# A change to a kernel

A Trainium2 kernel in raw Bass for eight cores. Each change is traced through the code before it is run; then its result is given, and at the end why.

## The inputs

The reference program's inputs, by name, type and shape, before any split over the cores:

~~~text
x: float32 [32, 128, 128]
ctx_1024: float32 [32, 77, 128]
g_xattn: float32 [2]
g_ffn: float32 [2]
L0_xattn_Wq: float32 [128, 128]
L0_xattn_Wkv: float32 [128, 256]
L0_xattn_Wo: float32 [128, 128]
L0_xattn_bo: float32 [128]
L0_ffn_W_enc: float32 [128, 256]
L0_ffn_b_enc: float32 [256]
L0_ffn_W_s2c: float32 [256, 64]
L0_ffn_b_s2c: float32 [64]
L0_ffn_Wr: float32 [64, 8]
L0_ffn_br: float32 [8]
L0_ffn_W1: float32 [8, 64, 128]
L0_ffn_b1: float32 [8, 128]
L0_ffn_W2: float32 [8, 128, 64]
L0_ffn_b2: float32 [8, 64]
L0_ffn_W_c2s: float32 [64, 256]
L0_ffn_b_c2s: float32 [256]
L0_ffn_W_dec: float32 [256, 128]
L0_ffn_b_dec: float32 [128]
L0_ffn_ln_g: float32 [128]
L0_ffn_ln_b: float32 [128]
L1_xattn_Wq: float32 [128, 128]
L1_xattn_bq: float32 [128]
L1_xattn_Wk: float32 [128, 128]
L1_xattn_bk: float32 [128]
L1_xattn_Wv: float32 [128, 128]
L1_xattn_bv: float32 [128]
L1_ffn_Wg: float32 [8, 128]
L1_ffn_routing_bias: float32 [8]
L1_ffn_W1: float32 [8, 341, 128]
L1_ffn_W2: float32 [8, 341, 128]
L1_ffn_W3: float32 [8, 128, 341]
L1_ffn_Ws1: float32 [341, 128]
L1_ffn_Ws2: float32 [341, 128]
L1_ffn_Ws3: float32 [128, 341]
~~~

## The kernel

This version passes the check below. Parts that the changes do not touch are left out, as marked.

~~~python
from contextlib import ExitStack
import numpy as np
import concourse.bass as bass
from concourse import mybir
CORES = 8
BATCHES, T, S, D = 32, 128, 77, 128
B = BATCHES // CORES
NB = 2
G = B // NB
GT = NB * T
AT, AS = B * T, B * S
HEADS = 16
# ... lines 13 to 17 left out
VP = 3 * (HD + 1)
E0, K0, M0, EH0, H0 = 8, 2, 64, 128, 256
E1, K1, H1 = 8, 4, D * 2 * 4 // 3
CH = -(-(E1 + 1) * H1 // 128)
W1C = CH * 128
GATED = -(-E1 * H1 // 128)
ORDER = [*range(GATED, CH), *range(GATED), *range(CH)]
EPS = 1e-5
ALU = mybir.AluOpType
ACT = mybir.ActivationFunctionType
AX = mybir.AxisListType
F32 = mybir.dt.float32
F32R = mybir.dt.float32r
BF16 = mybir.dt.bfloat16
F16 = mybir.dt.float16
def _columns(parts):
    at, n = {}, 0
    for name, width in parts:
        at[name] = (n, n + width)
        n += width
    return at, n
CC, NC_COLS = _columns((("ident", 128), ("cosq", T), ("sinq", T), ("cosk", S), ("sink", S), ("mask", NQ),
                        ("tri", E0 * E0)))
WA, NA_COLS = _columns((("q", D), ("qp", D), ("k", D), ("kp", D), ("v", D), ("o", D)))
WS, NS_COLS = _columns((("w1", E0 * EH0), ("w2", E0 * 2 * M0), ("c2s", H0), ("b2", 2 * M0)))
# ... lines 43 to 54 stand in the diff
class Signal:
    def __init__(self, sem, per):
        self.sem, self.per = sem, per
    def upto(self, g, k=None):
        return g * self.per + (self.per if k is None else k)
class Norm:
    def __init__(self, signal, sb, name, groups, n, tile, *stages):
        self.n, self.tile = n, tile
        self.stats = sb(f"{name}_stats", [128, groups * n, 6])
        self.mv = sb(f"{name}_mv", [128, groups * n, 2])
        self.work = sb(f"{name}_work", [128, 3, groups * n])
        self.steps = signal(f"{name}_steps", 2 * n + 2)
        self.rows, self.turned, self.full, self.high, self.low = (
            signal(f"{name}_{stage}", n if stage == "rows" else 1) if stage in stages else None
            for stage in ("rows", "turned", "full", "high", "low"))
    def mean(self, g, t):
        return self.mv[:, g * self.n + t, 0:1]
    def inverse(self, g, t):
        return self.work[:, 2, g * self.n + t:g * self.n + t + 1]
    def vector_stat(self, nc, g, t):
        nc.vector.bn_stats(self.stats[:, g * self.n + t, :], self.tile(g, t)).then_inc(self.steps.sem, 1)
    def vector_moment(self, nc, dve, g, t):
        dve.wait_ge(self.steps.sem, self.steps.upto(g, t + 1))
        nc.vector.bn_aggr(self.mv[:, g * self.n + t, :], self.stats[:, g * self.n + t, :]).then_inc(self.steps.sem, 1)
    def vector_moments(self, nc, dve, g):
# ... lines 80 to 90 left out
    def vector_rows(self, nc, dve, g, out):
        dve.wait_ge(self.steps.sem, self.steps.upto(g))
        for t in range(self.n):
            nc.vector.tensor_scalar(out[:, t, :], self.tile(g, t), self.mean(g, t), self.inverse(g, t),
                                    ALU.subtract, ALU.mult).then_inc(self.rows.sem, 1)
# ... lines 96 to 100 left out
    def scalar_full(self, nc, act, g, bank, out):
        act.wait_ge(self.turned.sem, self.turned.upto(g))
        nc.scalar.copy(out, bank[:, 0:self.n * T]).then_inc(self.full.sem, 1)
    def scalar_high(self, nc, act, g, bank, high):
        act.wait_ge(self.turned.sem, self.turned.upto(g))
        nc.scalar.copy(high, bank[:, 0:self.n * T]).then_inc(self.high.sem, 1)
    def vector_low(self, nc, dve, g, bank, high, low):
        dve.wait_ge(self.high.sem, self.high.upto(g))
        nc.vector.tensor_tensor(low, bank[:, 0:self.n * T], high.bitcast(F32), ALU.subtract).then_inc(self.low.sem, 1)
# ... lines 110 to 119 left out
        last = nc.vector.tensor_scalar(v, t, -0.5, 0.5, ALU.mult, ALU.add)
    elif step == "invert":
        last = nc.vector.reciprocal(v, v)
    elif step == "less":
        last = nc.vector.tensor_scalar(t, v, -1.0, None, ALU.add)
    else:
        last = nc.vector.tensor_tensor(t, t, t, ALU.mult)
    last.then_inc(unfold.sem, 1)
class Router:
# ... lines 129 to 159 left out
    def vector_shift(self, nc, dve, g):
# ... lines 161 to 167 left out
        nc.vector.tensor_tensor(self.d[:, :, :], self.lg[:, :, :], self.wide(self.top), ALU.subtract)\
            .then_inc(self.steps.sem, 1)
    def scalar_exp(self, nc, act, g):
        act.wait_ge(self.steps.sem, self.steps.upto(g, 2))
        if self.by_tanh:
            nc.scalar.activation(self.ex[:, :, :], self.d[:, :, :], ACT.Tanh, scale=TANH_SCALE).then_inc(self.exp.sem, 1)
# ... lines 174 to 178 left out
    def vector_step(self, nc, dve, g, i):
# ... lines 180 to 215 left out
        else:
            n = self.n
            dve.wait_ge(self.steps.sem, self.steps.upto(g, 8))
            nc.vector.tensor_tensor(self.parts[:, :, n:n + E0].bitcast(F32R), self.d[:, :, :], self.parts[:, :, 0:E0],
                                    ALU.subtract).then_inc(self.steps.sem, 1)
# ... lines 221 to 225 left out
    def scalar_keep(self, nc, act, g, bank, out):
        act.wait_ge(self.turned.sem, self.turned.upto(g))
        nc.scalar.copy(out, bank[:, 0:GT]).then_inc(self.ready.sem, 1)
def split_product(nc, out, w_high, w_low, m_high, m_low, start, stop):
    nc.tensor.matmul(out, w_low, m_high, start=start, stop=False)
    nc.tensor.matmul(out, w_high, m_low, start=False, stop=False)
    return nc.tensor.matmul(out, w_high, m_high, start=False, stop=stop)
TURN_LAG = 2
TAIL = 5
ROUTER_STEPS = {21: (0, 6), 22: (6, 10), 23: (10, 13)}
DOWN_LAG = 3
def build(nc, x_d, ctxt_d, gates_d, wa_d, rows_d, const_d, ws_d, wf_d, wl_d, sel0_d, sel1_d, w1_d, w2_d, w3_d, out_d):
    with ExitStack() as ctx:
        def sb(name, shape, dt=F32):
            return ctx.enter_context(nc.sbuf_tensor(name, shape, dt))
        def signal(name, per=1):
            return Signal(ctx.enter_context(nc.semaphore(name)), per)
        x = sb("x", [T, B, D])
        ctxt = sb("ctxt", [D, AS])
        const = sb("const", [128, NC_COLS])
        g_raw = sb("g_raw", [128, 4])
        tg = sb("tg", [128, 4])
        rows_in = sb("rows_in", [128, 2 * D])
        one_row = sb("one_row", [128, T])
        wf = sb("wf", [128, NF_COLS])
        wl = sb("wl", [128, NL_COLS])
# ... lines 252 to 257 stand in the diff
        exponent = sb("exponent", [128, B])
        sel0 = sb("sel0", [128, E0 * 128], F32R)
        banks = [ctx.enter_context(nc.psum_tensor(f"bank_{n}", [128, 512], F32)) for n in range(8)]
        def cc(name):
            a, b = CC[name]
            return const[:, a:b]
        def wcol(name, i=0, n=None, rows=128):
            a, b = WF[name]
            return wf[0:rows, a:b] if n is None else wf[0:rows, a + i * n:a + (i + 1) * n]
        def lcol(name):
            a, b = WL[name]
            return wl[:, a:b]
        def ws_parts(name, i, n=128):
            a = WK[name][0] + i * n
            return wsh[:, a:a + n], wsl[:, a:a + n]
        ident = cc("ident")
        const_in, x_in, wa_in, ctx_in = (signal(f"{n}_in", 16) for n in ("const", "x", "wa", "ctx"))
# ... lines 275 to 281 stand in the diff
        gate_tanh = signal("gate_tanh")
        zeroed = signal("zeroed")
        exponent_set = signal("exponent_set")
        sel0_zeroed, parts_zeroed, sel1_zeroed, rows_zeroed = (
            signal("sel0_zeroed"), signal("parts_zeroed", 2), signal("sel1_zeroed"), signal("rows_zeroed", 2))
        idle_ready = signal("idle_ready")
        half_b = sb("half_b", [128, 4])
        gl = sb("gl", [128, 2, D])
        f_xn = sb("f_xn", [T, G, NB, D])
        f_xt = sb("f_xt", [D, G, GT])
        te, tm = sb("te", [128, 2, GT]), sb("tm", [128, 2, GT])
        half_w = sb("half_w", [128, 2 * 2 * M0 + 2 * D])
        ones = sb("ones", [128, 128])
        idle = sb("idle", [128, 512], BF16)
        c_bias, dec_row = sb("c_bias", [128, 1]), sb("dec_row", [128, D])
# ... lines 297 to 303 stand in the diff
        d_norm = Norm(signal, sb, "d_norm", G, NB, lambda g, t: bank_dec[g][:, t * D:(t + 1) * D])
        router0 = Router(signal, sb, "router0", K0, cc("tri"), ident, 0, False)
        halves, gl_ready = signal("halves", 2), signal("gl_ready")
        bias_made, bias_ready = signal("bias_made"), signal("bias_ready", 2)
        enc_made, enc_tanh = signal("enc_made"), signal("enc_tanh", 2)
# ... lines 309 to 315 stand in the diff
        top, tot = sb("top", [T, NB]), sb("tot", [T, NB])
        xh1, xl1 = sb("xh1", [D, G, GT], F32R), sb("xl1", [D, G, GT], F32R)
        gt1 = sb("gt1", [128, G, GT], F32R)
        a_norm = Norm(signal, sb, "a_norm", G, NB, lambda g, t: x[:, g * NB + t, :], "rows", "turned", "full")
        b_norm = Norm(signal, sb, "b_norm", G, NB, lambda g, t: x[:, g * NB + t, :], "rows", "turned", "full", "high",
                      "low")
        router1 = Router(signal, sb, "router1", K1, cc("tri"), ident, 1, True)
        small_ready = signal("small_ready", 4)
        k1_made, k1_ready, v1_made, v1_ready = (signal(n) for n in ("k1_made", "k1_ready", "v1_made", "v1_ready"))
        q1_made, q1_ready, s_made, s_top, ss1_ready, ex1_ready, ex1_tanh = (
            signal(n) for n in ("q1_made", "q1_ready", "s_made", "s_top", "ss1_ready", "ex1_ready", "ex1_tanh"))
        ex1_halved, ex1_inverse, ex1_unfold = (signal(n) for n in ("ex1_halved", "ex1_inverse", "ex1_unfold"))
        tot_steps, p_turned, pt_ready, o_made, a_bias = (
            signal("tot_steps", 3), signal("p_turned"), signal("pt_ready"), signal("o_made"), signal("a_bias"))
        a_done, l1_made = signal("a_done", NB), signal("l1_made")
        h1_made, h2_made, gate_made, si_ready, ab_ready, ag_ready, down_made = (
            signal(n, CH) for n in ("h1_made", "h2_made", "gate_made", "si_ready", "ab_ready", "ag_ready", "down_made"))
        w3_in = [signal(f"w3_in_{i}", 16) for i in range(PARTS)]
        od_ready, od_turned, x_out, stored = signal("od_ready"), signal("od_turned"), signal("x_out"), signal("stored", 16)
        a0_norm = Norm(signal, sb, "a0_norm", 1, B, lambda g, t: x[:, t, :], "rows")
        x_turned, xt_ready = signal("x_turned"), signal("xt_ready")
        k_made, kcs, kf_ready, kb_ready = signal("k_made", 2), signal("kcs", 2), signal("kf_ready"), signal("kb_ready", NQ - 1)
        kb_last = signal("kb_last")
        v_made, v_part, v_rest, v_third = signal("v_made"), signal("v_part", 2), signal("v_rest"), signal("v_third")
        q_made, qcs = signal("q_made", 2), signal("qcs", 2)
# ... lines 341 to 349 left out
        with ExitStack() as a0:
            def sb0(name, shape, dt=F32):
                return a0.enter_context(nc.sbuf_tensor("a0_" + name, shape, dt))
# ... lines 353 to 355 left out
            qc = sb0("qc", [D, AT])
            qz = sb0("qz", [D, QUADS, AT])
            kc, ks, kf = (sb0(n, [D, AS]) for n in ("kc", "ks", "kf"))
            kb = sb0("kb", [D, NQ, B, S])
            vr1 = sb0("vr1", [S, AT])
            vx = sb0("vx", [S, B, HEADS, VP], BF16)
            mx = sb0("mx", [T, 2, NQ])
            ss = sb0("ss", [T, 3, NQ, S])
            p32 = sb0("p32", [S, 2, NQ * T])
            p1, p2 = sb0("p1", [S, 4, NQ * T], F16), sb0("p2", [S, 4, NQ * T], F16)
            rec = sb0("rec", [T, 2, HEADS])
            on = sb0("on", [T, 2, HEADS, HD])
            ot = sb0("ot", [D, 2, T])
        with ExitStack() as l1:
            def sb1(name, shape, dt=F32):
                return l1.enter_context(nc.sbuf_tensor("l1_" + name, shape, dt))
            w3 = sb1("w3", [128, W1C])
            sel1 = sb1("sel1", [128, W1C], F32R)
            od = sb1("od", [D, GT])
            a_xn, b_xn = sb1("a_xn", [T, NB, D]), sb1("b_xn", [T, NB, D])
            a_xt = sb1("a_xt", [D, GT])
            qt, x32 = sb1("qt", [D, GT]), sb1("x32", [D, GT])
            ss1, ex1 = sb1("ss1", [T, NB, S]), sb1("ex1", [T, NB, S])
            pt = sb1("pt", [S, GT])
        high_of = {"ws": wsh, "w1": w1h, "w2": w2h}
# ... lines 381 to 387 stand in the diff
        bank_h1, bank_h2, bank_gate, bank_d = banks[0:2], banks[2:4], banks[4], banks[5:7]
        heads = "s (b h c) -> s b h c"
        vx_parts = vx.rearrange("s b h (n c) -> s b h n c", n=3)
        def half(tile, g):
            return tile[:, g * GT:(g + 1) * GT]
        def sums():
            return bank_w[:, T + D:T + D + HEADS * (HD + 1)].rearrange("t (h c) -> t h c", h=HEADS)
        def is_gated(n):
            return ORDER[n] < GATED
        def wait_chunk(engine, n):
            if is_gated(n):
                engine.wait_ge(ag_ready.sem, gate_count(n))
            else:
                engine.wait_ge(ab_ready.sem, n + 1)
        def xh_of(g):
            return x[:, g * NB:(g + 1) * NB, :]
        def piece(tile_of, i):
            name, a, b, to = PIECES[i]
            return tile_of[name][:, to:to + b - a]
        def came(i):
            _, a, b, _ = PIECES[i]
            return ring[:, i % RING, 0:b - a]
        def after_attention0(engine):
            engine.wait_ge(w_done.sem, B)
            engine.wait_ge(x_done.sem, B)
            engine.wait_ge(p2_ready.sem, UNITS)
            engine.wait_ge(ot_ready.sem, B)
        def load_columns(engine, first, last, done):
            a, b = WA[first][0], WA[last][1]
            engine.dma_start(wa[:, a:b], wa_d[:, a:b]).then_inc(done.sem, 16)
        with nc.Block() as block:
            @block.sync
            def _(sp_):
                def load_piece(i):
                    name, a, b, _ = PIECES[i]
                    of = {"ws": ws_d, "w1": w1_d, "w2": w2_d}[name]
                    if i >= RING:
                        sp_.wait_ge(piece_low.sem, i - RING + 1)
                    sp_.dma_start(came(i), of[:, a:b]).then_inc(piece_in[i % RING].sem, 16)
                sp_.dma_start(x[:, :, :], x_d.rearrange("b t d -> t b d")).then_inc(x_in.sem, 16)
                sp_.dma_start(ctxt[:, :], ctxt_d).then_inc(ctx_in.sem, 16)
                load_columns(sp_, "k", "kp", wk_in)
                sp_.dma_start(const[:, :], const_d).then_inc(const_in.sem, 16)
                load_columns(sp_, "q", "qp", wq_in)
                load_columns(sp_, "v", "o", wa_in)
                sp_.wait_ge(wq_in.sem, 16)
                sp_.dma_start(wf[:, :], wf_d).then_inc(wf_in.sem, 16)
                sp_.dma_start(wl[:, :], wl_d).then_inc(wl_in.sem, 16)
                sp_.dma_start(g_raw[:, :], gates_d).then_inc(small_in.sem, 16)
                sp_.wait_ge(rows_zeroed.sem, 2)
                sp_.dma_start(rows_in[0:1, :], rows_d).then_inc(small_in.sem, 16)
# ... lines 439 to 444 stand in the diff
                for i in PART_ORDER:
                    own = slice(i * W1C // PARTS, (i + 1) * W1C // PARTS)
                    sp_.dma_start(w3[:, own], w3_d[:, own]).then_inc(w3_in[i].sem, 16)
                for g in range(G):
                    sp_.wait_ge(x_out.sem, g + 1)
                    sp_.dma_start(out_d[g * NB:(g + 1) * NB].rearrange("b t d -> t b d"), xh_of(g))\
                        .then_inc(stored.sem, 16)
                sp_.wait_ge(stored.sem, 16 * G)
            @block.gpsimd
            def _(pool):
                def second_part(u):
                    pool.wait_ge(p1_ready.sem, u + 1)
                    if u >= 4:
                        pool.wait_ge(pv_done.sem, u - 3)
                    nc.gpsimd.tensor_tensor(p2[:, u % 4, :], p32[:, u % 2, :], p1[:, u % 4, :], ALU.subtract)\
                        .then_inc(p2_ready.sem, 1)
                def piece_low_(i):
                    pool.wait_ge(piece_high.sem, i + 1)
                    nc.gpsimd.tensor_tensor(piece(low_of, i), came(i), piece(high_of, i).bitcast(F32), ALU.subtract)\
                        .then_inc(piece_low.sem, 1)
                def ffn_bias(g):
                    pool.wait_ge(gl_ready.sem, 1)
                    pool.wait_ge(f_norm.rows.sem, f_norm.rows.upto(g))
                    nc.gpsimd.tensor_tensor(xh_of(g), xh_of(g), gl[:, 1:2, :].to_broadcast([T, NB, D]), ALU.add)\
                        .then_inc(f_bias.sem, 1)
# ... lines 470 to 493 left out
                nc.gpsimd.tensor_tensor(vx_parts[:, :, :, 2, 0:HD], vr1.rearrange(heads, b=B, h=HEADS),
                                        vx_parts[:, :, :, 1, 0:HD], ALU.subtract).then_inc(v_third.sem, 1)
# ... lines 496 to 533 left out
            def _(act):
# ... lines 535 to 542 left out
                def turned(b):
                    act.wait_ge(on_turned.sem, b + 1)
                    nc.scalar.copy(ot[:, b % 2, :], bank_w[:, 0:T]).then_inc(ot_ready.sem, 1)
                def piece_high_(i):
                    act.wait_ge(piece_in[i % RING].sem, 16 * (i // RING + 1))
                    nc.scalar.copy(piece(high_of, i), came(i)).then_inc(piece_high.sem, 1)
                def front_turned(g):
                    f_norm.scalar_full(nc, act, g, bank_f[g], f_xt[:, g, :])
                def front_tanh(g):
# ... lines 552 to 555 left out
                        act.wait_ge(c_made.sem, g)
                    for i in range(2):
                        nc.scalar.activation(te[:, i, :], bank_f[g][:, i * GT:(i + 1) * GT], ACT.Tanh,
                                             bias=half_b[:, i:i + 1], scale=0.5).then_inc(enc_tanh.sem, 1)
                def front_input(g):
                    act.wait_ge(c_made.sem, g + 1)
                    if g == 0:
                        act.wait_ge(bias_ready.sem, 2)
                    if g:
                        act.wait_ge(l_made.sem, g)
                        act.wait_ge(c_ready.sem, g)
                    nc.scalar.activation(c32[:, :], bank_f[g][:, 0:GT], ACT.Identity, bias=c_bias[:, :])\
                        .then_inc(c_full.sem, 1)
                def front_high(g):
                    act.wait_ge(c_made.sem, g + 1)
                    nc.scalar.activation(cs[:, g, :], bank_f[g][:, 0:GT], ACT.Identity, bias=c_bias[:, :])\
                        .then_inc(c_high.sem, 1)
                def front_keep(g):
                    router0.scalar_keep(nc, act, g, bank_f[g], gt0[:, g, :])
                def relu(n):
                    act.wait_ge(z_made.sem, n + 1)
                    if n >= 2:
                        act.wait_ge(hp_ready.sem, n - 1)
                    nc.scalar.activation(r[:, n % 2, :], bank_z[n % 2][:, 0:GT], ACT.Relu, bias=wcol("b1", n % E0, 1))\
                        .then_inc(r_ready.sem, 1)
# ... lines 581 to 594 stand in the diff
                        act.wait_ge(q1_made.sem, g)
                    a_norm.scalar_full(nc, act, g, bank_p, a_xt[:, :])
                def a_queries(g):
                    act.wait_ge(q1_made.sem, g + 1)
                    if g == 0:
                        act.wait_ge(small_ready.sem, 4)
                    if g:
                        act.wait_ge(s_made.sem, g)
                    nc.scalar.activation(qt[:, :], bank_p[:, 0:GT], ACT.Identity, bias=bqs[:, :], scale=D ** -0.5)\
                        .then_inc(q1_ready.sem, 1)
                def a_exps(g):
                    act.wait_ge(ss1_ready.sem, g + 1)
                    if g:
                        act.wait_ge(p_turned.sem, g)
                        act.wait_ge(tot_steps.sem, tot_steps.upto(g - 1, 1))
                    if g:
                        nc.scalar.activation(ex1[:, :, :], ss1[:, :, :], ACT.Tanh, scale=TANH_SCALE)\
                            .then_inc(ex1_tanh.sem, 1)
                    else:
                        nc.scalar.activation(ex1[:, :, :], ss1[:, :, :], ACT.Exp).then_inc(ex1_ready.sem, 1)
                def a_turned(g):
                    act.wait_ge(p_turned.sem, g + 1)
                    if g:
                        act.wait_ge(o_made.sem, g)
                    nc.scalar.copy(pt[:, :], bank_r[0:S, 0:GT]).then_inc(pt_ready.sem, 1)
# ... lines 620 to 631 left out
                def output(g):
# ... lines 633 to 635 left out
                    nc.scalar.copy(od[:, :], bank_d[g][:, 0:GT]).then_inc(od_ready.sem, 1)
                def queries_turned(g):
                    act.wait_ge(x_turned.sem, g + 1)
                    nc.scalar.copy(half(xt, g), [bank_m, bank_t[0]][g][:, 0:GT])\
# ... lines 640 to 649 left out
                nc.scalar.copy(vx_parts[:, :, :, 0, 0:HD], bank_w[0:S, :].rearrange(heads, b=B, h=HEADS))\
                    .then_inc(v_part.sem, 1)
                act.wait_ge(v_rest.sem, 1)
                nc.scalar.copy(vx_parts[:, :, :, 1, 0:HD], vr1.rearrange(heads, b=B, h=HEADS)).then_inc(v_part.sem, 1)
                for u in range(UNITS):
                    exps(u)
                    if u == 2:
                        act.wait_ge(small_in.sem, 32)
                        nc.scalar.activation(tg[:, :], g_raw[:, :], ACT.Tanh).then_inc(gate_tanh.sem, 1)
# ... lines 659 to 667 left out
                    if u == 6:
# ... lines 669 to 671 left out
                        nc.scalar.copy(dec_row[:, :], bank_m[:, 2:2 + D]).then_inc(bias_ready.sem, 1)
# ... lines 673 to 681 left out
                nc.scalar.copy(v1[:, :], bank_s[1][0:S, :]).then_inc(v1_ready.sem, 1)
# ... lines 683 to 748 left out
            def _(dve):
# ... lines 750 to 761 left out
                def shift(u):
# ... lines 763 to 765 left out
                    nc.vector.tensor_tensor(ss[:, u % 3, :, :], scores_of(u),
                                            mx[:, u % 2, :].rearrange("t (j o) -> t j o", o=1).to_broadcast([T, NQ, S]),
                                            ALU.subtract).then_inc(ss_ready.sem, 1)
# ... lines 769 to 778 left out
                        dve.wait_ge(on_turned.sem, b - 1)
                    nc.vector.tensor_tensor(on[:, b % 2, :, :], sums()[:, :, 0:HD],
                                            rec[:, b % 2, :].rearrange("t (h o) -> t h o", o=1)
                                            .to_broadcast([T, HEADS, HD]), ALU.mult).then_inc(on_ready.sem, 1)
                def residual0(b):
                    dve.wait_ge(w_done.sem, b + 1)
                    nc.vector.scalar_tensor_tensor(out=x[:, b, :], in0=bank_w[:, T:T + D], scalar=tg[:, 0:1],
                                                   in1=x[:, b, :], op0=ALU.mult, op1=ALU.add).then_inc(x_done.sem, 1)
                def front_norm(g):
                    dve.wait_ge(x_done.sem, NB * (g + 1))
                    f_norm.vector_moments(nc, dve, g)
                def front_rows(g):
                    f_norm.vector_rows(nc, dve, g, f_xn[:, g, :, :])
                def front_input_low(g):
                    dve.wait_ge(c_full.sem, g + 1)
                    dve.wait_ge(c_high.sem, g + 1)
                    low = cs[M0:128, g, :]
                    nc.vector.tensor_tensor(low, c32[M0:128, :], low.bitcast(F32), ALU.subtract).then_inc(c_ready.sem, 1)
                def front_logits(g):
                    dve.wait_ge(l_made.sem, g + 1)
                    router0.vector_logits(nc, dve, g, bank_f[g], wcol("br"))
                    router0.vector_shift(nc, dve, g)
                def gated0(n):
                    dve.wait_ge(r_ready.sem, n + 1)
                    dve.wait_ge(g_made.sem, n + 1)
                    if n >= 3:
# ... lines 805 to 814 stand in the diff
                        dve.wait_ge(f_done.sem, f_done.upto(g - 1))
                    dve.wait_ge(d_norm.steps.sem, d_norm.steps.upto(g, NB + t + 1))
                    nc.vector.scalar_tensor_tensor(out=dn[:, t, :], in0=bank_dec[g][:, t * D:(t + 1) * D],
                                                   scalar=d_norm.mean(g, t), in1=gl[:, 0, :], op0=ALU.subtract,
                                                   op1=ALU.mult).then_inc(dn_ready.sem, 1)
                def tail_add(g):
                    dve.wait_ge(d_norm.steps.sem, d_norm.steps.upto(g))
                    dve.wait_ge(dn_ready.sem, dn_ready.upto(g))
                    dve.wait_ge(f_bias.sem, g + 1)
                    for t in range(NB):
                        nc.vector.scalar_tensor_tensor(out=x[:, g * NB + t, :], in0=dn[:, t, :],
                                                       scalar=d_norm.inverse(g, t), in1=x[:, g * NB + t, :],
                                                       op0=ALU.mult, op1=ALU.add).then_inc(f_done.sem, 1)
                def a_norm_(g):
                    dve.wait_ge(f_done.sem, f_done.upto(g))
                    a_norm.vector_moments(nc, dve, g)
                def a_rows(g):
                    if g:
                        dve.wait_ge(a_norm.turned.sem, g)
                    a_norm.vector_rows(nc, dve, g, a_xn[:, :, :])
                def a_shift(g):
                    scores = bank_p[:, 0:NB * S].rearrange("t (b s) -> t b s", b=NB)
                    dve.wait_ge(s_made.sem, g + 1)
                    nc.vector.tensor_reduce(top[:, :], scores, AX.X, ALU.max).then_inc(s_top.sem, 1)
                    dve.wait_ge(s_top.sem, g + 1)
                    if g:
                        dve.wait_ge(ex1_ready.sem, g)
                    nc.vector.tensor_tensor(ss1[:, :, :], scores,
                                            top.rearrange("t (b o) -> t b o", o=1).to_broadcast([T, NB, S]),
                                            ALU.subtract).then_inc(ss1_ready.sem, 1)
# ... lines 845 to 915 left out
                def rows0(t):
                    nc.vector.tensor_scalar(xn[:, t, :], x[:, t, :], a0_norm.mean(0, t), a0_norm.inverse(0, t),
                                            ALU.subtract, ALU.mult).then_inc(a0_norm.rows.sem, 1)
# ... lines 919 to 955 left out
                for u in range(UNITS):
# ... lines 957 to 960 left out
                    if u == 0:
                        dve.wait_ge(v_part.sem, 1)
                        nc.vector.tensor_tensor(vr1.rearrange(heads, b=B, h=HEADS),
                                                bank_w[0:S, :].rearrange(heads, b=B, h=HEADS),
                                                vx_parts[:, :, :, 0, 0:HD], ALU.subtract).then_inc(v_rest.sem, 1)
# ... lines 966 to 972 left out
                        if u // QUADS == 2:
                            dve.wait_ge(gate_tanh.sem, 1)
                        residual0(u // QUADS - 2)
                        if u // QUADS == 3:
                            front_norm(0)
                    if u == 2 * QUADS + 1:
                        dve.wait_ge(wl_in.sem, 16)
                        dve.wait_ge(parts_zeroed.sem, 2)
                        nc.vector.memset(router1.parts[:, :, E1:E1 + 1], 1.0).then_inc(small_ready.sem, 1)
                        nc.vector.memset(router1.parts[:, :, 2 * E1 + 1:2 * E1 + 2], 0.0).then_inc(small_ready.sem, 1)
                        nc.vector.tensor_scalar(bqs[:, :], lcol("bq"), D ** -0.5, None, ALU.mult)\
                            .then_inc(small_ready.sem, 1)
                        dve.wait_ge(gate_tanh.sem, 1)
                        nc.vector.tensor_scalar(bvt[:, :], lcol("bv"), tg[:, 1:2], None, ALU.mult)\
                            .then_inc(small_ready.sem, 1)
                front_rows(0)
                output(B - 2)
                residual0(B - 2)
                output(B - 1)
                front_logits(0)
                front_input_low(0)
                router0.vector_gates(nc, dve, 0)
                residual0(B - 1)
                front_norm(1)
                for e in range(E0):
# ... lines 998 to 1004 stand in the diff
                    tail_centre(0, t)
                tail_add(0)
                a_norm_(0)
                front_input_low(1)
                front_logits(1)
                after_attention0(dve)
                a_rows(0)
                router0.vector_gates(nc, dve, 1)
                a_shift(0)
                gated0(E0)
                a_totals(0)
                gated0(E0 + 1)
                gated0(E0 + 2)
                a_residual(0)
                b_norm_(0)
                gated0(E0 + 3)
                gated0(E0 + 4)
                b_rows(0)
# ... lines 1023 to 1029 stand in the diff
                    if 2 <= n < G * CH - 1:
                        gated1(n - 2)
                    if n == 11:
                        a_invert(1)
                    router_steps = router1.plan[slice(*ROUTER_STEPS.get(n, (0, 0)))]
                    for k in router_steps[:1]:
                        router1.vector_step(nc, dve, 1, k)
                    product(n)
                    if n == G * CH - 2:
                        gated1(n - 1)
                    if n == 0:
                        for k in router1.plan[1:6]:
                            router1.vector_step(nc, dve, 0, k)
                    if n == 1:
                        for k in router1.plan[6:]:
                            router1.vector_step(nc, dve, 0, k)
                    if n == 2:
                        dve.wait_ge(d_made.sem, G)
                        d_norm.vector_moments(nc, dve, 1)
                        for t in range(NB):
                            tail_centre(1, t)
                    if n == 3:
                        tail_add(1)
                        a_norm_(1)
                    if n == 6:
                        a_rows(1)
# ... lines 1056 to 1080 left out
            def _(pe):
                def keep_warm(bank, n):
                    for _ in range(n):
                        nc.tensor.matmul(bank[:, :], idle[:, 0:128], idle[:, :], start=True, stop=True)
# ... lines 1085 to 1180 left out
                def hidden(n):
# ... lines 1182 to 1191 left out
                    high, low = ws_parts("w1", e)
                    nc.tensor.matmul(bank_z[n % 2][:, 0:GT], low, cs[:, g, :], start=True, stop=False)
                    nc.tensor.matmul(bank_z[n % 2][:, 0:GT], high, cs[:, g, :], start=False, stop=True)\
                        .then_inc(z_made.sem, 1)
                def spread_gate0(n):
                    g, e = divmod(n, E0)
                    if n == 0:
                        pe.wait_ge(sel0_in.sem, 16)
                    if e == 0:
                        pe.wait_ge(router0.ready.sem, g + 1)
                    if n >= 2:
                        pe.wait_ge(hp_ready.sem, n - 1)
                    nc.tensor.matmul(bank_g[n % 2][:, 0:GT], sel0[:, e * 128:(e + 1) * 128], gt0[:, g, :], start=True,
                                     stop=True).then_inc(g_made.sem, 1)
                def expert_out(n):
                    g, e = divmod(n, E0)
                    if e == 0:
                        if g == 0:
                            pe.wait_ge(piece_low.sem, small)
                            pe.wait_ge(we2_in.sem, 16)
                        if g:
                            pe.wait_ge(ys_ready.sem, g)
                        high, low = ws_parts("b2", 0)
                        nc.tensor.matmul(bank_y[:, 0:GT], low, gt0[:, g, :], start=True, stop=False)
                        nc.tensor.matmul(bank_y[:, 0:GT], high, gt0[:, g, :], start=False, stop=False)
                    pe.wait_ge(hp_ready.sem, n + 1)
                    nc.tensor.matmul(bank_y[:, 0:GT], we2[:, e * 2 * M0:(e + 1) * 2 * M0], hp[:, n % 3, :], start=False,
# ... lines 1219 to 1229 stand in the diff
                    else:
                        pe.wait_ge(router1.logits.sem, 1)
                    for t in range(NB):
                        nc.tensor.matmul(bank_dec[g][:, t * D:(t + 1) * D], one_row[:, :], dec_row[:, :], start=t == 0,
                                         stop=False, skip_group_check=True)
                def tail_decode(g):
                    for i in range(2):
                        pe.wait_ge(m_tanh.sem, m_tanh.upto(g, i + 1))
                        for t in range(NB):
                            last = nc.tensor.matmul(bank_dec[g][:, t * D:(t + 1) * D], tm[:, i, t * T:(t + 1) * T],
                                                    half_weights("dec", i), start=False, stop=i == 1 and t == NB - 1,
                                                    skip_group_check=True)
                    last.then_inc(d_made.sem, 1)
                def a_turn(g):
                    pe.wait_ge(dn_ready.sem, dn_ready.upto(g))
                    a_norm.tensor_turn(nc, pe, g, bank_p, a_xn, ident)
                def a_queries(g):
                    pe.wait_ge(a_norm.full.sem, g + 1)
                    nc.tensor.matmul(bank_p[:, 0:GT], lcol("q"), a_xt[:, :], start=True, stop=True)\
                        .then_inc(q1_made.sem, 1)
                def a_scores(g):
                    pe.wait_ge(q1_ready.sem, g + 1)
                    if g:
                        pe.wait_ge(router1.logits.sem, g)
                    for t in range(NB):
# ... lines 1255 to 1285 left out
                def b_gates(g):
                    pe.wait_ge(b_norm.low.sem, g + 1)
                    router1.tensor_turn(nc, pe, g, bank_r)
                def w_of(high, low, c):
                    return high[:, c * 128:(c + 1) * 128], low[:, c * 128:(c + 1) * 128]
                def up(n):
                    g, c = n // CH, ORDER[n]
                    if n % CH == 0:
                        pe.wait_ge(b_norm.low.sem, g + 1)
# ... lines 1295 to 1312 left out
                def spread_gate1(n):
# ... lines 1314 to 1316 left out
                    if c == 0:
                        if g == 0:
                            pe.wait_ge(sel1_in.sem, 16)
                            pe.wait_ge(ys_ready.sem, G)
# ... lines 1321 to 1344 left out
                keep_warm(bank_t[1], 12)
# ... lines 1346 to 1363 left out
                keep_warm(bank_t[1], 2)
# ... lines 1365 to 1373 left out
                keep_warm(bank_t[1], 2)
# ... lines 1375 to 1394 left out
                keep_warm(bank_s[1], 1)
# ... lines 1396 to 1400 left out
                weigh(UNITS - 2)
                front_input(0)
                weigh(UNITS - 1)
                values()
                front_logits(0)
                out_turn(B - 1)
                hidden(0)
                keep_warm(bank_t[0], 2)
                out_project(B - 1)
                hidden(1)
                keep_warm(bank_t[0], 4)
                front_gates(0)
                keep_warm(bank_t[0], 1)
                spread_gate0(0)
                spread_gate0(1)
                for e in range(2, E0):
                    if e == 4:
                        front_turn(1)
                    if e == 6:
                        front_encode(1)
                    hidden(e)
                    spread_gate0(e)
                    expert_out(e - 2)
                for n in range(E0 - 2, E0):
                    expert_out(n)
# ... lines 1426 to 1432 stand in the diff
                hidden(E0)
                hidden(E0 + 1)
                a_turn(0)
                keep_warm(bank_y, 1)
                a_queries(0)
                keep_warm(bank_y, 2)
                a_scores(0)
                front_gates(1)
                keep_warm(bank_y, 1)
                for e in range(2):
                    spread_gate0(E0 + e)
                for e in range(2, E0):
                    hidden(E0 + e)
                    spread_gate0(E0 + e)
                    if e == 3:
                        a_turn_weights(0)
                    expert_out(E0 + e - 2)
                    if e == 4:
                        a_attend(0)
                b_turn(0)
                for n in range(E0 - 2, E0):
                    expert_out(E0 + n)
                b_logits(0)
                tail_spikes(1)
                for n in range(G * CH):
# ... lines 1458 to 1525 left out
def _weights(i):
# ... lines 1527 to 1532 left out
    ws = _pack(WS, NS_COLS, {
        "w1": twice(np.transpose(i["L0_ffn_W1"], (1, 0, 2)).reshape(M0, E0 * EH0), 0),
        "w2": twice(np.transpose(i["L0_ffn_W2"], (1, 0, 2)), 2),
        "c2s": twice(i["L0_ffn_W_c2s"], 0), "b2": twice(twice(i["L0_ffn_b2"], 1), 0)})
    wf = _pack(WF, NF_COLS, {
        "enc": i["L0_ffn_W_enc"],
        "s2c": twice(i["L0_ffn_W_s2c"].reshape(2, 128, M0).transpose(1, 0, 2), 2), "wr": i["L0_ffn_Wr"],
# ... lines 1540 to 1548 left out
    w1, w2 = np.zeros((128, W1C), np.float32), np.zeros((128, W1C), np.float32)
    w1[:, :n] = np.concatenate([i["L1_ffn_W1"].reshape(-1, D), i["L1_ffn_Ws1"]]).T
# ... lines 1551 to 1553 left out
    return {
# ... lines 1555 to 1557 left out
        "wf": wf, "wl": wl, "sel0": sel0, "sel1": sel1, "w1": w1, "w2": w2,
# ... lines 1559 to 1565 left out
    for core in range(CORES):
# ... lines 1567 to 1575 left out
~~~

## The check

Each version is built for the chip and then run in the instruction-level simulator with its race detector on. The run must end, and the outputs must be finite and agree with the reference within bounds. A version can fail by a data race, a semaphore race, a deadlock, NaN or inf, wrong values, a read of memory that it has not written, or a refusal by the build. The simulator fills memory that was never written with NaN and refuses most reads of bytes that still belong to an earlier tile. The race detector takes semaphore waits and drains, with what follows from them, as order. Queue order serves between TensorE's matmuls and transposes, except in the row-tile case below; on another engine it does not order a compute instruction's write after an earlier compute instruction's read, whatever the distance. It also counts as data races, when nothing orders them, two engines on one PSUM bank and 32-partition quadrant, reads included; two matmuls from different row tiles of one tiling mode into one bank and quadrant; and two Pool instructions in which different Q7 cores both read or both write the same 16 partitions, the cores being counted from each operand's start partition. A wait on an engine's compute instruction covers its earlier compute instructions. Most reads of SBUF or PSUM bytes last written under another tensor's name are refused, padding included.

## Change 1, to the kernel above

~~~diff
--- before.py
+++ after.py
@@ -43,12 +43,12 @@
 WF, NF_COLS = _columns((("enc", H0), ("s2c", 2 * 2 * M0), ("dec", 2 * D), ("wr", E0), ("b_enc", 2), ("b_c2s", 2), ("b_s2c", 1),
                         ("b1", E0), ("br", E0), ("ln_g", D), ("ln_b", D)))
 WL, NL_COLS = _columns((("q", D), ("k", D), ("v", D), ("bq", 1), ("bk", 1), ("bv", D), ("wg", E1), ("rb", E1)))
-WK, NK_COLS = _columns((("w1", E0 * EH0), ("c2s", H0), ("b2", 2 * M0)))
+WK, NK_COLS = _columns((("w1", E0 * EH0), ("b2", 2 * M0)))
 RING = 8
 PARTS = 4
 PART_ORDER = (PARTS - 1, *range(PARTS - 1))
 SMALL = [("ws", at[0], at[1], to) for at, to in (
-    ((0, 512), 0), ((512, 1024), 512), ((WS["c2s"][0], NS_COLS), WK["c2s"][0]))]
+    ((0, 512), 0), ((512, 1024), 512), ((WS["b2"][0], NS_COLS), WK["b2"][0]))]
 PIECES = SMALL + [(w, i * W1C // PARTS, (i + 1) * W1C // PARTS, i * W1C // PARTS) for i in PART_ORDER
                   for w in ("w1", "w2")]
 PIECE = max(b - a for _, a, b, _ in PIECES)
@@ -252,6 +252,7 @@
         ring = sb("ring", [128, RING, PIECE])
         wsh, wsl = sb("wsh", [128, NK_COLS], F32R), sb("wsl", [128, NK_COLS], F32R)
         we2 = sb("we2", [128, E0 * 2 * M0])
+        wc2s = sb("wc2s", [M0, H0])
         w1h, w1l = sb("w1h", [128, W1C], F32R), sb("w1l", [128, W1C], F32R)
         w2h, w2l = sb("w2h", [128, W1C], F32R), sb("w2l", [128, W1C], F32R)
         table = sb("table", [128, 1])
@@ -275,7 +276,7 @@
         wk_in, wq_in = signal("wk_in", 16), signal("wq_in", 16)
         small_in = signal("small_in", 32)
         wf_in, wl_in, sel0_in, sel1_in = (signal(f"{n}_in", 16) for n in ("wf", "wl", "sel0", "sel1"))
-        we2_in = signal("we2_in", 16)
+        we2_in, wc2s_in = signal("we2_in", 16), signal("wc2s_in", 16)
         piece_in = [signal(f"piece_in_{i}", 16) for i in range(RING)]
         piece_high = signal("piece_high")
         piece_low = signal("piece_low")
@@ -297,7 +298,7 @@
         c32 = sb("c32", [128, GT])
         cs = sb("cs", [128, G, GT], F32R)
         gt0 = sb("gt0", [128, G, GT], F32R)
-        ys = sb("ys", [128, GT], F32R)
+        ys = sb("ys", [M0, GT])
         dn = sb("dn", [T, NB, D])
         f_norm = Norm(signal, sb, "f_norm", G, NB, lambda g, t: x[:, g * NB + t, :], "rows", "turned", "full")
         bank_dec = [banks[7], banks[7]]
@@ -309,7 +310,7 @@
         c_made, c_full, c_high, c_ready, l_made = (signal(n) for n in ("c_made", "c_full", "c_high", "c_ready", "l_made"))
         z_made, g_made, r_ready, hp_ready, y_made = (
             signal(n, E0) for n in ("z_made", "g_made", "r_ready", "hp_ready", "y_made"))
-        ys_high, ys_ready, m_made, d_made = (signal(n) for n in ("ys_high", "ys_ready", "m_made", "d_made"))
+        ys_ready, m_made, d_made = signal("ys_ready"), signal("m_made", 2), signal("d_made")
         m_tanh, dn_ready, f_bias, f_done = signal("m_tanh", 2), signal("dn_ready", NB), signal("f_bias"), signal("f_done", NB)
         bqs, bvt = sb("bqs", [128, 1]), sb("bvt", [128, D])
         kt, v1 = sb("kt", [D, AS]), sb("v1", [S, AT])
@@ -381,7 +382,8 @@
         low_of = {"ws": wsl, "w1": w1l, "w2": w2l}
         small, after_w2 = len(SMALL), len(SMALL) + 2 * PARTS
         bank_s, bank_t, bank_o, bank_w, bank_m = banks[0:2], banks[2:4], banks[4:6], banks[6], banks[7]
-        bank_z, bank_g, bank_y, bank_c = banks[0:2], banks[2:4], banks[4], banks[5]
+        bank_z, bank_g, bank_y = banks[0:2], banks[2:4], banks[4]
+        bank_spikes = [banks[5], banks[4]]
         bank_f = [banks[7], banks[6]]
         bank_p, bank_r = banks[7], banks[6]
         bank_q = [banks[4:6], [banks[7], banks[6]]]
@@ -439,6 +441,7 @@
                 load_piece(0)
                 load_piece(1)
                 sp_.dma_start(we2[:, :], ws_d[:, WS["w2"][0]:WS["w2"][1]]).then_inc(we2_in.sem, 16)
+                sp_.dma_start(wc2s[:, :], ws_d[0:M0, WS["c2s"][0]:WS["c2s"][1]]).then_inc(wc2s_in.sem, 16)
                 for i in range(2, len(PIECES)):
                     load_piece(i)
                 after_attention0(sp_)
@@ -581,14 +584,14 @@
                 def tail_high(g):
                     act.wait_ge(y_made.sem, y_made.upto(g))
                     if g:
-                        act.wait_ge(m_made.sem, g)
-                    nc.scalar.copy(ys[:, :], bank_y[:, 0:GT]).then_inc(ys_high.sem, 1)
+                        act.wait_ge(m_made.sem, m_made.upto(g - 1))
+                    nc.scalar.copy(ys[:, :], bank_y[0:M0, 0:GT]).then_inc(ys_ready.sem, 1)
                 def tail_tanh(g):
-                    act.wait_ge(m_made.sem, g + 1)
                     if g:
                         act.wait_ge(d_made.sem, g)
                     for i in range(2):
-                        nc.scalar.activation(tm[:, i, :], bank_c[:, i * GT:(i + 1) * GT], ACT.Tanh,
+                        act.wait_ge(m_made.sem, m_made.upto(g, i + 1))
+                        nc.scalar.activation(tm[:, i, :], bank_spikes[i][:, 0:GT], ACT.Tanh,
                                              bias=half_b[:, 2 + i:3 + i], scale=0.5).then_inc(m_tanh.sem, 1)
                 def a_turned_rows(g):
                     if g:
@@ -805,10 +808,6 @@
                         dve.wait_ge(y_made.sem, n - 2)
                     nc.vector.tensor_tensor(hp[:, n % 3, :], bank_g[n % 2][:, 0:GT], r[:, n % 2, :], ALU.mult)\
                         .then_inc(hp_ready.sem, 1)
-                def tail_low(g):
-                    dve.wait_ge(ys_high.sem, g + 1)
-                    nc.vector.tensor_tensor(ys[M0:128, :], bank_y[M0:128, 0:GT], ys[M0:128, :].bitcast(F32), ALU.subtract)\
-                        .then_inc(ys_ready.sem, 1)
                 def tail_centre(g, t):
                     dve.wait_ge(gl_ready.sem, 1)
                     if g:
@@ -998,7 +997,7 @@
                     gated0(e)
                     if e == 1:
                         front_rows(1)
-                tail_low(0)
+                dve.wait_ge(ys_ready.sem, 1)
                 dve.wait_ge(d_made.sem, 1)
                 d_norm.vector_moments(nc, dve, 0)
                 for t in range(NB):
@@ -1023,7 +1022,7 @@
                 for e in range(5, E0):
                     gated0(E0 + e)
                 b_low(0)
-                tail_low(1)
+                dve.wait_ge(y_made.sem, y_made.upto(1))
                 b_logits(0)
                 router1.vector_step(nc, dve, 0, router1.plan[0])
                 for n in range(G * CH):
@@ -1219,11 +1218,11 @@
                                      stop=e == E0 - 1).then_inc(y_made.sem, 1)
                 def tail_spikes(g):
                     pe.wait_ge(ys_ready.sem, g + 1)
+                    if g == 0:
+                        pe.wait_ge(wc2s_in.sem, 16)
                     for i in range(2):
-                        high, low = ws_parts("c2s", i)
-                        nc.tensor.matmul(bank_c[:, i * GT:(i + 1) * GT], low, ys[:, :], start=True, stop=False)
-                        last = nc.tensor.matmul(bank_c[:, i * GT:(i + 1) * GT], high, ys[:, :], start=False, stop=True)
-                    last.then_inc(m_made.sem, 1)
+                        nc.tensor.matmul(bank_spikes[i][:, 0:GT], wc2s[:, i * 128:(i + 1) * 128], ys[:, :], start=True,
+                                         stop=True).then_inc(m_made.sem, 1)
                 def tail_decode_rows(g):
                     if g == 0:
                         pe.wait_ge(router0.ready.sem, 1)
@@ -1426,7 +1425,7 @@
                 front_input(1)
                 tail_spikes(0)
                 tail_decode_rows(0)
-                keep_warm(bank_y, 2)
+                keep_warm(bank_z[0], 2)
                 tail_decode(0)
                 front_logits(1)
                 keep_warm(bank_y, 8)
~~~

### Trace

1. Hunks in order.
 - `WK` loses "c2s", and the third `SMALL` piece starts at `WS["b2"]`.
 - New SBUF tile `wc2s` [64, 256] F32 and new semaphore `wc2s_in`.
 - `ys` becomes [64, 256] F32.
 - `ys_high` goes, and `m_made` gets per=2.
 - `bank_c` becomes `bank_spikes = [banks[5], banks[4]]`.
 - Sync gains one DMA for `wc2s`.
 - `tail_high` copies 64 rows and raises `ys_ready`; `tail_tanh` waits per half and reads banks 5 and 4.
 - `tail_low` goes. Its calls become `dve.wait_ge(ys_ready.sem, 1)` and `dve.wait_ge(y_made.sem, y_made.upto(1))`.
 - `tail_spikes` becomes two fp32 matmuls, each raising `m_made`.
 - One `keep_warm(bank_y, 2)` becomes `keep_warm(bank_z[0], 2)`.

2. Columns. `WS` has w1 at 0..1024, w2 at 1024..2048, c2s at 2048..2304 and b2 at 2304..2432. `WK` now has w1 at 0..1024 and b2 at 1024..1152. The third piece reads 2304..2432 and goes to 1024..1152, so 128 columns fill `wsh`/`wsl` exactly. `ws_parts("b2", 0)` starts at 1024. The piece count stays 3 + 8, so ring slots and `small` keep their values. `PIECE` is still 768, because W1C = 24·128 = 3072 and a quarter of that is 768. Every byte of b2 is written before `pe.wait_ge(piece_low.sem, small)` lets it be read.

3. Space and semaphores. `wsh` and `wsl` each shrink by 256·4 B, 2048 B per partition in total. `wc2s` adds 1024 B and `ys` keeps 1024 B, so SBUF use falls. One semaphore is gone and one is new.

4. Is the new product the same value? `"c2s": twice(i["L0_ffn_W_c2s"], 0)` repeats M0 rows, so rows 0:64 by 256 columns are the plain matrix. b2 and w2 are doubled on the output axis, so `bank_y` rows 0:64 hold y, and rows 64:128 held the copy used for the low part. The product is therefore `wc2s.T @ ys` with K = 64, and output [128, 256] for each i. Both operands are F32 in SBUF, start at partition 0, and have equal partition counts. The output of 256 fp32 is 1 KiB, inside one bank as the Trainium skill's PSUM page requires. `we2` is already an F32 stationary operand. The values agree.

5. Who writes `wc2s` before its first read? The sync DMA does, under its own name, with `wc2s_in` += 16. PE waits for 16 at g = 0, and g = 1 follows on the same engine. The wait is for the full count, which the skill's DMA page gives as the only value meaning that all data landed. Closed.

6. The `ys` handshake.
 - g = 0: ACT waits `y_made` 8, copies `bank_y[0:M0]`, and raises `ys_ready` to 1. PE waits for 1.
 - g = 1: ACT waits `y_made` 16 and `m_made.upto(0)` = 2, so both matmuls have read `ys` before it is rewritten. PE then waits `ys_ready` 2.
 - `tail_tanh` waits `m_made` 1 and 2, then 3 and 4.
 `expert_out(8)` restarts bank 4 after `ys_ready` 1. The DVE read of bank 4 rows 64:128 no longer exists, so its ordering is no longer owed.

7. Bank 4 at g = 0. Could PE overwrite bank 4 before ACT has read y? `tail_spikes(0)` waits `ys_ready` 1, which the copy raises, so no. Can later PE writes meet `tail_tanh(0)` reading bank 4? The next PE items are `tail_decode_rows(0)` (bank 7), `keep_warm(bank_z[0], 2)` (bank 0), and `tail_decode(0)`, which waits `m_tanh` 1 and then 2. `keep_warm(bank_y, 8)` follows that, as do the warm-ups of 1, 2 and 1, and then `expert_out(8)`. Had the first warm-up stayed in bank 4 it would have hit the spikes. It was moved, so this holds.

8. Bank 0 for the moved warm-up. Its last readers are `relu(6)` (n%2 = 0) and, before that, even n. `expert_out(7)` waited `hp_ready` 8, `gated0(7)` waited `r_ready` 8, and ACT raised the eighth only after `relu(6)`. PE is therefore ordered behind the read. `hidden(8)` starts bank 0 with `start=True` later. Nothing is lost.

9. Bank 5. `tail_spikes(1)` with i = 0 writes it after `tail_decode(0)` waited `m_tanh` 2, so `tail_tanh(0)` is finished. Row tiles: in bank 4 the K = 64 matmul comes after the K = 128 ones whose completion ACT observed, and the later bank 4 writers come after `m_tanh`. No two row tiles overlap there at g = 0.

10. DVE waits. The removed `tail_low(0)` carried `ys_high` 1; the replacement waits `ys_ready` 1, raised by the same ACT copy. The removed `tail_low(1)` carried `ys_high` 2, hence `y_made` 16; the replacement waits `y_made` 16 directly. `gated0(15)` is issued before it, so PE can reach 16 and no cycle forms. After the `ys_ready` 1 wait, `d_made` 1 needs only ACT, PE and the `wc2s` DMA.

11. Bank 4 at g = 1 is the hard place. `bank_gate` is `banks[4]`. `spread_gate1` prints `pe.wait_ge(ys_ready.sem, G)` at c == 0, and that no longer covers `tail_tanh(1)` reading spikes from bank 4. What orders them? ORDER starts 22, 23, 0 (GATED = 22, CH = 24), so the first gated chunk is n = 2. Its gates come from router1 steps that DVE runs at n = 0 and n = 1, then `b_gates(0)`, then an ACT copy. DVE waits `d_made` G after `product(2)` and reaches `gated1(2)` only at n = 4. `tail_decode(1)` waits `m_tanh` 4, and its result is needed at DVE n = 2. If PE issues it before the first `spread_gate1`, the read is over. An ACT keep copy placed after `tail_tanh(1)` would close it too.

12. The PE loop body and the ACT order there are left out, so the position of `tail_decode(1)` and any bank 4 warm-up between are not seen. Bank 5 already had the same need, for `bank_d[0]` at lag 3 against the old `bank_c`. The printed consumers place the decode early, and no printed line contradicts this.

13. Weighing: layout, values, startup and the g = 0 handshakes all close. The riskiest new access is the ACT read of bank 4 in `tail_tanh(1)` against `spread_gate1` at n = 2. The line expected to close it is `pe.wait_ge(m_tanh.sem, m_tanh.upto(g, i + 1))` in `tail_decode(1)`, whose `d_made` DVE needs at n = 2. A pass is the forecast, with a bank 4 data race as the remaining risk.

Verdict before the run: it passes the check (chance of passing: 77 in 100).

### Result

The version passed the check. It also gave the right result on a Trainium2 chip.

## Why change 1 passed

A near version failed with a data race:

~~~text
PsumBankConflict: PSUM bank conflict (core 0): Activation READ(bank_5) and the earlier PE WRITE(bank_5) both use PSUM bank 5, partitions 0-31, and nothing orders them: the earlier instruction is PE instruction #320 and engine Activation is only synchronized with PE instructions through #319.
Prior Instruction I-2030 :  PE Matmult out=[dt.float32@bank_5_set+256:[[512, 128], [1, 256]]] in=[dt.float32@ys_set:[[256, 64], [1, 256]], dt.float32@wc2s_set+128:[[256, 64], [1, 128]]] start_tensor_calc=True stop_tensor_calc=True tile_size=(64, 128) tile_position=(0, 0)  update:S[m_made]++1
[cut]
~~~

From that version to this one:

~~~diff
--- before.py
+++ after.py
@@ -383,5 +383,6 @@
         small, after_w2 = len(SMALL), len(SMALL) + 2 * PARTS
         bank_s, bank_t, bank_o, bank_w, bank_m = banks[0:2], banks[2:4], banks[4:6], banks[6], banks[7]
-        bank_z, bank_g, bank_y, bank_c = banks[0:2], banks[2:4], banks[4], banks[5]
+        bank_z, bank_g, bank_y = banks[0:2], banks[2:4], banks[4]
+        bank_spikes = [banks[5], banks[4]]
         bank_f = [banks[7], banks[6]]
         bank_p, bank_r = banks[7], banks[6]
@@ -591,5 +592,5 @@
                     for i in range(2):
                         act.wait_ge(m_made.sem, m_made.upto(g, i + 1))
-                        nc.scalar.activation(tm[:, i, :], bank_c[:, i * GT:(i + 1) * GT], ACT.Tanh,
+                        nc.scalar.activation(tm[:, i, :], bank_spikes[i][:, 0:GT], ACT.Tanh,
                                              bias=half_b[:, 2 + i:3 + i], scale=0.5).then_inc(m_tanh.sem, 1)
                 def a_turned_rows(g):
@@ -1221,6 +1222,6 @@
                         pe.wait_ge(wc2s_in.sem, 16)
                     for i in range(2):
-                        nc.tensor.matmul(bank_c[:, i * GT:(i + 1) * GT], wc2s[:, i * 128:(i + 1) * 128], ys[:, :],
-                                         start=True, stop=True).then_inc(m_made.sem, 1)
+                        nc.tensor.matmul(bank_spikes[i][:, 0:GT], wc2s[:, i * 128:(i + 1) * 128], ys[:, :], start=True,
+                                         stop=True).then_inc(m_made.sem, 1)
                 def tail_decode_rows(g):
                     if g == 0:
@@ -1425,5 +1426,5 @@
                 tail_spikes(0)
                 tail_decode_rows(0)
-                keep_warm(bank_y, 2)
+                keep_warm(bank_z[0], 2)
                 tail_decode(0)
                 front_logits(1)
~~~

The risky spot is the finer handshake in `tail_tanh`: the first tanh now starts after `m_made` 1, while the second spikes matmul may still be writing. What keeps it right is `bank_spikes = [banks[5], banks[4]]`: the two halves sit in different banks, so the ACT read of half 0 and the PE write of half 1 share none.

The near version kept both halves in `bank_c`. Its message shows PE writing `bank_5_set+256`, the second half, against an Activation read of bank_5, with Activation synchronized only through the matmul before (#319, likely half 0). The columns are disjoint, yet the rule, stated by the check and by the Trainium skill's PSUM page, goes by bank and 32-partition quadrant.

Using bank 4 for half 1 is sound at g = 0. ACT's copy of y raises `ys_ready`, on which `tail_spikes` waits. The warm-up moved to `bank_z[0]`, so the next bank 4 writer printed, `keep_warm(bank_y, 8)`, comes after `tail_decode(0)`, which waits for both `m_tanh` counts. At g = 1 the order before layer 1's use of bank 4 rests on lines left out; the run found no fault there.

The trace in hindsight. The forecast was right. Steps 6 and 7 carry it: the per-half `m_made` waits and the bank 4 order through `m_tanh`. The trace never asked whether the half 0 read meets the half 1 write in one bank, the near version's fault; it listed banks 5 and 4 without using the split.

Step 8 holds: `r_ready` 8 is raised by `relu(7)`, which follows `relu(6)` on the same engine, and the check lets a wait on an engine's compute instruction cover its earlier compute instructions.

Step 9's "`tail_tanh(0)` is finished" holds, since PE waited `m_tanh` 2. Steps 11 and 12 rested on left-out PE and ACT lines, and "The printed consumers place the decode early" is a guess; the pass settles that doubt for the checker, and the chip run gave the right result.

To carry over. When a wait on a pair of matmuls is split so that a reader starts after the first, check that the second does not write the PSUM bank and quadrant being read, even at other columns, and follow any bank newly borrowed to its next writer, warm-up matmuls included.
